# A change to a kernel

A Trainium2 kernel in raw Bass. Each change is traced through the code before it is run; then its result is given, and at the end why.

## The inputs

The reference program's inputs, by name, type and shape:

~~~text
x: float32 [4, 512, 256]
ctx_1024: float32 [4, 64, 256]
L0_attn_w_q: float32 [256, 256]
L0_attn_w_k: float32 [256, 256]
L0_attn_w_v: float32 [256, 256]
L0_attn_w_o: float32 [256, 256]
L0_xattn_wq: float32 [256, 256]
L0_xattn_bq: float32 [256]
L0_xattn_wk: float32 [256, 256]
L0_xattn_bk: float32 [256]
L0_xattn_wv: float32 [256, 256]
L0_xattn_bv: float32 [256]
L0_xattn_wo: float32 [256, 256]
L0_xattn_bo: float32 [256]
L0_ffn_router_w: float32 [8, 256]
L0_ffn_w1: float32 [8, 1024, 256]
L0_ffn_w2: float32 [8, 256, 1024]
~~~

## The kernel

This version passes the check below. Parts that the changes do not touch are left out, as marked.

~~~python
from contextlib import ExitStack
import concourse.bass as bass
from concourse import mybir
F32 = mybir.dt.float32
F32R = mybir.dt.float32r
BF16 = mybir.dt.bfloat16
I32 = mybir.dt.int32
U32 = mybir.dt.uint32
ALU = mybir.AluOpType
ACT = mybir.ActivationFunctionType
AX = mybir.AxisListType
P = 128
NB, S, D = 4, 512, 256
H, HD = 16, 16
SC = 64
T = NB * S
NT = T // P
QT = S // P
KD = D // P
NE, FF = 8, 1024
KF = FF // P
HG = 4
# ... lines 23 to 33 stand in the diff
Q_PART = (0, 0, 1, 1, 0, 2)
K_PART = (0, 1, 0, 1, 2, 0)
ROWS = HD * len(Q_PART)
MROWS = ROWS + 3
CAP = T // P
# ... lines 39 to 42 left out
def decoder_layer(nc, x, xT, ctxT, wqT, wkT, wvT, woT, xwq, xbq, xwk, xbk, xwv, xbv, xwo, xbo,
                  rwT, w1T, w2T, out):
    ctx = ExitStack()
    KB = 1024
    BASE = 16512
    R_CONST = BASE
    R_Q = R_CONST + 11 * KB + 768
    R_K = R_Q + 64 * KB
    R_V = R_K + 64 * KB
    R_O = R_V + 16 * KB
    R_P = R_O + 32 * KB
    R_END = R_P + 20 * KB
    assert R_END <= nc.sbuf_usable_end, (R_END, nc.sbuf_usable_end)
    place = {}
    def sb(name, cols, dt, region, rows=P):
        width = cols * (2 if dt == BF16 else 4)
        at = place.get(region, region)
        place[region] = at + (width + 31) // 32 * 32
        return nc.alloc_sbuf_tensor_at(name, [rows, cols], dt, offset=at)
    def sem(name):
        return ctx.enter_context(nc.semaphore(name))
    def ds(start, n):
        return slice(start, start + n) if isinstance(start, int) else bass.ds(start, n)
# ... lines 66 to 72 stand in the diff
    ltri = sb("ltri", P, BF16, R_CONST)
    onesb = sb("onesb", P, BF16, R_CONST)
    upto = sb("upto", NE * NE, F32, R_CONST, 1)
    first_row = sb("first_row", NE, F32, R_CONST)
    steps = sb("steps", CAP, F32, R_CONST, 1)
# ... lines 78 to 84 left out
    same = sb("same", QT * NE, F32, R_CONST)
# ... lines 86 to 89 left out
    more = sb("more", NE, F32, R_CONST)
# ... lines 91 to 97 left out
    ends = sb("ends", NE, F32, R_CONST, 1)
    wide = sb("wide", NSLOT * NE, F32, R_CONST, 1)
    wide2 = sb("wide2", NSLOT * NE, F32, R_CONST, 1)
    planf = [sb(f"planf{i}", NSLOT, F32, R_CONST, 1) for i in range(3)]
    plan = [sb(f"plan{i}", NSLOT, I32, R_CONST, 1) for i in range(2)]
# ... lines 103 to 118 stand in the diff
    xTb = [sb(f"xTb{b}", KD * S, F32, R_K) for b in range(NB)]
    assert place[R_K] <= R_K + 32 * KB
    oT = sb("oT", NB * NU * S, F32, R_O)
    probs = [sb(f"probs{i}", S, F32, R_P) for i in range(8)]
    Y_REG = R_K + 48 * KB
# ... lines 124 to 133 stand in the diff
    wo_s = sb("wo_s", wn, F32, LATE)
    xwk_s = sb("xwk_s", wn, F32, LATE)
    xwv_s = sb("xwv_s", wn, F32, LATE)
    ctx_s = sb("ctx_s", wn, F32, LATE)
    xwq_s = sb("xwq_s", wn, F32, LATE)
    xwo_s = sb("xwo_s", wn, F32, LATE)
    bv_s = sb("bv_s", D, F32, LATE, SC)
    bo_s = sb("bo_s", D, F32, LATE)
    rw_s = sb("rw_s", KD * NE, F32, LATE)
# ... lines 143 to 145 left out
    assert place[LATE] <= R_K + 48 * KB
    X_REG = R_K
    place[X_REG] = X_REG
    q2t = sb("q2t", KD * S, F32, X_REG)
    parts2 = sb("parts2", KD * 3 * S, BF16, X_REG)
    v2u = sb("v2u", H * VW, F32, X_REG)
    nmx2 = sb("nmx2", H * QT, F32, X_REG)
    mres2 = sb("mres2", H * QT, F32, X_REG)
    m32 = sb("m32", 3 * H * QT, BF16, X_REG)
    mT2 = sb("mT2", 2 * P, BF16, X_REG, 3 * 8 * QT)
    k2t = sb("k2t", KD * NB * SC, F32, X_REG)
    assert place[X_REG] <= X_REG + 16 * KB
    place[X_REG] = X_REG + 16 * KB
    v2all = sb("v2all", NB * D, F32, X_REG, SC)
    k2parts = sb("k2parts", KD * 3 * NB * SC, BF16, X_REG)
    k2st = sb("k2st", H * NB * SC, BF16, X_REG, MROWS)
    place[R_P] = R_P
    probs2 = [sb(f"probs2_{i}", S, F32, R_P) for i in range(8)]
    assert place[X_REG] <= LATE
    place[Y_REG] = Y_REG
    osb = [sb(f"osb{i}", D, F32, Y_REG) for i in range(2)]
    o2 = [sb(f"o2_{i}", D, F32, Y_REG) for i in range(2)]
    ybuf = [sb(f"ybuf{i}", D, F32, Y_REG) for i in range(QT)]
    xTs = sb("xTs", KD * S, F32, Y_REG)
    rec = [sb(f"rec{i}", H, F32, Y_REG) for i in range(2)]
    bst = [sb(f"bst{i}", 6, F32, Y_REG) for i in range(QT)]
    mv = sb("mv", 2 * QT, F32, Y_REG)
    ve = sb("ve", QT, F32, Y_REG)
    rstd = sb("rstd", QT, F32, Y_REG)
    assert place[Y_REG] <= R_K + 64 * KB
    EW = KF * D
    place[R_Q] = R_Q
    wexp = sb("wexp", NE * EW, F32, R_Q)
    place[R_O] = R_O
    w1c = [sb(f"w1c{i}", KD * FF, F32, R_O) for i in range(2)]
    hidT = [sb(f"hidT{i}", FF, F32, R_O) for i in range(2)]
    xt = [sb(f"xt{i}", D, F32, R_O) for i in range(2)]
    xtT = [sb(f"xtT{i}", D, F32, R_O) for i in range(2)]
    yw = [sb(f"yw{i}", D, F32, R_O) for i in range(2)]
    mt = sb("mt", 2 * NSLOT, F32, R_O)
    fst = [sb(f"fst{i}", 6, F32, R_O) for i in range(NT)]
    fmv = sb("fmv", 2 * NT, F32, R_O)
    fve = sb("fve", NT, F32, R_O)
    fnm = sb("fnm", NT, F32, R_O)
    frs = sb("frs", NT, F32, R_O)
    fmr = sb("fmr", NT, F32, R_O)
    assert place[R_O] <= R_P
    ps = ctx.enter_context(nc.psum_tensor("ps", [P, 8, 512], F32))
    scr2 = nc.dram_tensor("scr_q2", [NB, D, 3, S], BF16).ap()
# ... lines 195 to 198 left out
    s_w = [sem(f"w{n}_loaded") for n in "qkv"]
    s_pad = sem("pad_ready")
    s_padded = sem("metas_padded")
    s_late = sem("late_weights_loaded")
# ... lines 203 to 268 left out
    s_xt0 = sem("gather_buffers_cleared")
    s_fr = sem("final_rstd_ready")
    s_fn = sem("final_normed")
    s_fl = sem("final_normed_last")
    s_out = sem("output_stored")
# ... lines 274 to 290 stand in the diff
    s_mfree = sem("max_scores_used")
    s_mrow = [sem("max_rows_even_loaded"), sem("max_rows_odd_loaded")]
    s_e = sem("scores_ready")
    s_exp = sem("probs_ready")
    s_pv = sem("pv_done")
# ... lines 296 to 301 left out
        return mt[:, 2 * t + c:2 * t + c + 1]
    block = ctx.enter_context(nc.Block())
    def max_slot(w, k):
        turned = w if k >= TURN_AT else max(w - 1, 0)
        return TILES * w + k + turned
# ... lines 307 to 329 stand in the diff
        for hh in range(2):
            for r in range(3):
                queue.dma_start(qst[ROWS + r:ROWS + r + 1, ds(b * H * S + hh * H * S // 2, H * S // 2)]
                             .rearrange("p (a t) -> p a t", t=P),
                             mT2[8 * QT * r:8 * QT * (r + 1), hh * P:(hh + 1) * P]).then_inc(s_m2l, 16)
    @block.sync
    def _(sp):
        def load_x(b):
            sp.dma_start(xTb[b][:, :].rearrange("p (k n) -> p k n", k=KD),
                         xT.rearrange("(k p) n -> p k n", p=P)[:, :, b * S:(b + 1) * S]).then_inc(s_xT[b], 16)
        def load_w(w_s, w, s):
            sp.dma_start(w_s[:, :].rearrange("p (k n) -> p k n", k=KD), w.rearrange("(k p) n -> p k n", p=P)).then_inc(s, 16)
        load_w(wq_s, wqT, s_w[0])
        load_w(wk_s, wkT, s_w[1])
        load_w(wv_s, wvT, s_w[2])
        load_x(1)
# ... lines 346 to 351 stand in the diff
        def load_biases():
            for b_s, bias in ((bq_s, xbq), (bk_s, xbk)):
                sp.dma_start(b_s[:, :], bias[:, :]).then_inc(s_late, 16)
            for b_s, bias, rows in ((bv_s, xbv, SC), (bo_s, xbo, P)):
                sp.dma_start(b_s[:, :], bias.unsqueeze(0).to_broadcast([rows, D])).then_inc(s_late, 16)
        def load_ones():
            sp.wait_ge(s_const, 1)
# ... lines 359 to 388 stand in the diff
        sp.wait_ge(s_k2st, 16)
        for g, r in enumerate(K_PART):
            sp.dma_start(k2st[HD * g:HD * g + HD, :].rearrange("d (h t) -> d h t", h=H),
                         scrk2[:, r].rearrange("(h d) t -> d h t", d=HD)).then_inc(s_k2, 16)
        for b in range(NB):
# ... lines 394 to 400 left out
            for g, r in enumerate(Q_PART):
                sp.dma_start(qst[HD * g:HD * g + HD, ds(b * H * S, H * S)].rearrange("d (h t) -> d h t", h=H),
                             scr2[ds(b, 1), :, r].rearrange("b (h d) t -> d (b h) t", d=HD)).then_inc(s_q2l, 16)
# ... lines 404 to 448 left out
            sp.dma_start(out_v[:, QT * b:QT * (b + 1), :], xr_v[:, QT * b:QT * (b + 1), :]).then_inc(s_out, 16)
        sp.wait_ge(s_out, 16 * NB)
    @block.gpsimd
    def _(pool):
# ... lines 453 to 464 stand in the diff
        pool.tensor_copy(identb[:, :], identf[:, :]).then_inc(s_ident, 1)
        def copy(to, of):
            v = one[0:of.shape[0], :]
            for _ in of.shape[2:]:
# ... lines 469 to 483 stand in the diff
        def fill(ins):
            filled[0] += 1
            ins.then_inc(s_fill, 1)
        fill(pool.memset(halves[:, :], -0.5))
# ... lines 488 to 500 left out
        assert filled[0] == FILLED
# ... lines 502 to 504 left out
        def split_q2(b):
            pool.wait_ge(s_q2c[2], b + 1)
            p_v = parts2[:, :].rearrange("p (m r t) -> p m r t", m=KD, r=3)
            pool.tensor_tensor(p_v[:, :, 2, :], q2t[:, :].rearrange("p (m t) -> p m t", m=KD), p_v[:, :, 1, :],
                               ALU.subtract).then_inc(s_q2c[3], 1)
        pool.wait_ge(s_pv, NB * NU * QT)
# ... lines 511 to 522 left out
        def v2_batch(b):
            pool.wait_ge(s_pv2, QT * b)
            copy(v2u[0:SC, :].rearrange("p (h c) -> p h c", c=VW)[:, :, 0:HD],
                             v2all[:, ds(b * D, D)].rearrange("p (h d) -> p h d", d=HD)).then_inc(s_v2u, 1)
        def add_bias(b):
            v = xr[:, ds(b * QT * D, QT * D)].rearrange("p (t n) -> p t n", t=QT)
            pool.tensor_tensor(v, v, bo_s[:, :].unsqueeze(1).to_broadcast([P, QT, D]), ALU.add).then_inc(s_xb, 1)
        pool.wait_ge(s_v2, 1)
        pool.wait_ge(s_v2u, 10)
        pool.wait_ge(s_late, 16 * LATE_LOADS)
# ... lines 533 to 557 left out
        def checked():
            pool.reg_add(last_row, nothing, T - 1)
            return dict(bounds_check=last_row, oob_is_err=False)
        def gather(t):
            for group, (lo, hi) in enumerate(META_GROUPS):
# ... lines 563 to 569 left out
        def scatter(t):
# ... lines 571 to 573 left out
            pool.indirect_dma_start(acc, bass.IndirectOffsetOnAxis(slot_meta(t, 0).bitcast(U32), 0),
                                    yw[t % 2][:, :], None, **checked(),
                                    compute_op=ALU.add).then_inc(s_sc, 16)
# ... lines 577 to 585 left out
        for b in range(NB):
            sl = slice(QT * b, QT * (b + 1))
            pool.wait_ge(s_fv, 2 * (b + 1))
            pool.tensor_tensor(frs[:, sl], fve[:, sl], halves[:, 0:QT], ALU.pow).then_inc(s_fr, 1)
            pool.wait_ge(s_fr, b + 1)
            pool.tensor_tensor(fmr[:, sl], fnm[:, sl], frs[:, sl], ALU.mult).then_inc(s_fm, 1)
    @block.scalar
# ... lines 593 to 605 stand in the diff
                act.wait_ge(s_vones, 2)
            if half == 0 and b >= 2:
                act.wait_ge(s_pv, NU * QT * (b - 1))
            act.activation(vu[b % 2][:, :].rearrange("p (t h c) -> p t h c", t=QT, c=VW)[:, 2 * half:2 * half + 2, :, 0:HD],
# ... lines 610 to 618 stand in the diff
            if e % HG == 0 and e >= 8:
                act.wait_ge(s_pv, e // HG - 1)
            act.activation(probs[e % 8][:, :], ps[:, 3 + e % 3, :], ACT.Exp).then_inc(s_exp, 1)
            for b, name in projections_at(e):
                evict(b, name)
        def copy_o2(ph, n):
            act.wait_ge(s_tp2[ph], n + 1)
            act.activation(o2[n % 2][:, :], ps[:, 2 + n % 2, 0:D], ACT.Copy).then_inc(s_o2[ph], 1)
        def copy_xT(ph, b, pair):
            act.wait_ge(s_tp3[ph], 2 * b + pair + 1)
            act.activation(xTs[:, :].rearrange("p (k t) -> p k t", k=KD)[:, :, 2 * P * pair:2 * P * (pair + 1)],
                           ps[:, 6, :].rearrange("p (k t) -> p k t", k=KD), ACT.Copy).then_inc(s_xTs[ph], 1)
        q_v = parts2[:, :].rearrange("p (m r t) -> p m r t", m=KD, r=3)
        q2t_v = q2t[:, :].rearrange("p (m t) -> p m t", m=KD)
        def q2_out(b, m):
            act.wait_ge(s_q2, 2 * b + m + 1)
            act.wait_ge(s_q2c[3], b)
            act.activation(q2t[:, m * S:(m + 1) * S], ps[:, 7 - m, :], ACT.Identity, bias=bq4_s[:, m:m + 1],
                           scale=SCALE).then_inc(s_q2t, 1)
        def q2_part1(b):
            act.wait_ge(s_q2t, 2 * b + 2)
            act.wait_ge(s_q2st, 16 * b)
            act.activation(q_v[:, :, 0, :], q2t_v, ACT.Copy).then_inc(s_q2c[0], 1)
        def q2_part2(b):
            act.wait_ge(s_q2c[1], b + 1)
            act.activation(q_v[:, :, 1, :], q2t_v, ACT.Copy).then_inc(s_q2c[2], 1)
# ... lines 645 to 665 left out
        def exps2(b):
            for h in range(H):
                act.wait_ge(s_e2, H * b + h + 1)
                if h % HG == 0 and not (isinstance(b, int) and h < 8):
                    act.wait_ge(s_pv2, NU * b + h // HG - 1)
# ... lines 671 to 675 left out
        def store_x2(b):
            for k, dst in enumerate((x2d, acc)):
# ... lines 678 to 696 left out
        def copy_xtT(t, j):
            act.wait_ge(s_tpx, t + 1)
            act.activation(xtT[j % 2][:, :], ps[:, 6, 0:D], ACT.Copy).then_inc(s_xtT, 1)
# ... lines 700 to 716 left out
        for n in range(NT - QT):
            act.wait_ge(s_fm, n // QT + 1)
            act.activation(xr[:, n * D:(n + 1) * D], xr[:, n * D:(n + 1) * D], ACT.Identity, bias=fmr[:, n:n + 1],
                           scale=frs[:, n:n + 1]).then_inc(s_fn, 1)
    @block.vector
    def _(dve):
        def row_max(w, k):
            n, (qt, i) = max_slot(w, k), divmod(k, HG)
            dve.wait_ge(s_mready, n + 1)
            dve.tensor_reduce(nmx[w % 2][:, QT * i + qt:QT * i + qt + 1], ps[:, n % 3, :], AX.X, ALU.max,
                              negate=True).then_inc(s_mfree, 1)
        def max_T(w):
            n = turn_slot(w)
            dve.wait_ge(s_mready, n + 1)
            if w >= 2:
                dve.wait_ge(s_mrow[w % 2], 16 * HG * MAX_ROWS * (w // 2))
            dve.tensor_copy(mT_hi[w % 2][:, :], ps[0:TILES, n % 3, 0:P]).then_inc(s_mhi, 1)
            dve.wait_ge(s_mhi, w + 1)
            dve.tensor_tensor(mT_lo[w % 2][:, :], ps[0:TILES, n % 3, 0:P], mT_hi[w % 2][:, :], ALU.subtract).then_inc(s_mfree, 1)
        def maxima(t):
            w, k = divmod(t, TILES)
            if w < UNITS:
                row_max(w, k)
            if w > 0 and k == TURN_AT - 1 and w < UNITS:
# ... lines 741 to 773 stand in the diff
            dve.tensor_tensor(v2all[:, :].rearrange("p (b n) -> p b n", b=NB),
                              bank(0, 2)[0:SC, :].rearrange("p (b n) -> p b n", b=NB),
                              bv_s[:, :].unsqueeze(1).to_broadcast([SC, NB, D]), ALU.add).then_inc(s_v2, 1)
            dve.tensor_scalar(bq4_s[:, :], bq_s[:, :], SCALE, None, ALU.mult).then_inc(s_bq4, 1)
        def context_k():
            dve.wait_ge(s_c, 2)
            for m in range(KD):
                dve.tensor_scalar(k2t[:, m * NB * SC:(m + 1) * NB * SC], ps[:, 2, m * NB * SC:(m + 1) * NB * SC],
                                  bk_s[:, m:m + 1], None, ALU.add).then_inc(s_k2c[0], 1)
# ... lines 783 to 787 left out
            dve.tensor_tensor(k2t_v, k2t_v, k_v[:, :, 0, :], ALU.subtract).then_inc(s_k2c[2], 1)
            dve.wait_ge(s_k2c[2], 1)
            dve.tensor_copy(k_v[:, :, 1, :], k2t_v).then_inc(s_k2c[3], 1)
            dve.wait_ge(s_k2c[3], 1)
            dve.tensor_tensor(k_v[:, :, 2, :], k2t_v, k_v[:, :, 1, :], ALU.subtract).then_inc(s_k2c[4], 1)
# ... lines 793 to 805 stand in the diff
                o_out(e // TILES - 1)
            for b, name in projections_at(e):
                evict(b, name)
            if e == CONTEXT_V:
# ... lines 810 to 812 left out
        o_out(UNITS - 1)
        def norm_o(ph, n):
            o_v = ps[:, n % 2, :].rearrange("p (h c) -> p h c", c=VW)
            dve.wait_ge(s_tp1[ph], n + 1)
            dve.reciprocal(rec[n % 2][:, :].unsqueeze(2), o_v[:, :, HD:HD + 1]).then_inc(s_rec[ph], 1)
            dve.wait_ge(s_rec[ph], n + 1)
            dve.tensor_tensor(osb[n % 2][:, :].rearrange("p (h d) -> p h d", d=HD), o_v[:, :, 0:HD],
                              rec[n % 2][:, :].unsqueeze(2).to_broadcast([P, H, HD]), ALU.mult).then_inc(s_on[ph], 1)
        def add_residual(ph, n):
# ... lines 822 to 825 left out
            dve.tensor_tensor(ybuf[t][:, :], ps[:, 4 + n % 2, 0:D], xr[:, n * D:(n + 1) * D], ALU.add).then_inc(s_y[ph], 1)
# ... lines 827 to 830 left out
            if t == QT - 1:
                dve.wait_ge(s_mv[ph], n + 1)
                dve.tensor_scalar(ve[:, :], mv[:, :].rearrange("p (t c) -> p t c", c=2)[:, :, 1], EPS, None,
                                  ALU.add).then_inc(s_ve[ph], 1)
        def normalise(ph, b):
            dve.wait_ge(s_rstd[ph], b + 1)
            for t in range(QT):
                n = QT * b + t
                dve.tensor_scalar(xr[:, n * D:(n + 1) * D], ybuf[t][:, :], mv[:, 2 * t:2 * t + 1], rstd[:, t:t + 1],
                                  ALU.subtract, ALU.mult).then_inc(s_xn[ph], 1)
# ... lines 841 to 853 left out
        def q2_rest(b):
            dve.wait_ge(s_q2c[0], b + 1)
            q2t_v = q2t[:, :].rearrange("p (m t) -> p m t", m=KD)
            dve.tensor_tensor(q2t_v, q2t_v, parts2[:, :].rearrange("p (m r t) -> p m r t", m=KD, r=3)[:, :, 0, :],
                              ALU.subtract).then_inc(s_q2c[1], 1)
# ... lines 859 to 869 left out
        def max2_parts(b):
# ... lines 871 to 877 left out
            dve.tensor_tensor(v(mres2), v(nmx2), out3[:, :, 0, :], ALU.subtract).then_inc(s_m2s, 1)
# ... lines 879 to 881 left out
            dve.tensor_tensor(out3[:, :, 2, :], v(mres2), out3[:, :, 1, :], ALU.subtract).then_inc(s_m2p, 1)
        def max2_T(b, at=6):
            dve.wait_ge(s_m2t, b + 1)
            dve.wait_ge(s_m2l, 96 * b)
            dve.tensor_copy(mT2[:, :], ps[:, at, :].bitcast(BF16)[0:3 * 8 * QT, 0:2 * P]).then_inc(s_m2c, 1)
        def o2_out(b, g):
            dve.wait_ge(s_pv2, NU * b + g + 1)
            dve.tensor_copy(oT[:, ds((NU * b + g) * S, S)], ps[:, 7, :]).then_inc(s_oev2, 1)
# ... lines 890 to 946 left out
        def slots(b):
# ... lines 948 to 955 left out
            with nc.allow_low_precision(reason="row numbers are whole"):
                dve.tensor_reduce(slot[b % 2][:, :], prod[:, :].rearrange("p (a e) -> p a e", e=NE), AX.X, ALU.add).then_inc(s_slot, 1)
# ... lines 958 to 986 left out
        plan_step(dve.tensor_tensor(w3, cnt[:, :].unsqueeze(2).to_broadcast([1, NE, CAP]),
                                    steps[:, :].unsqueeze(1).to_broadcast([1, NE, CAP]), ALU.is_gt))
        plan_step(dve.tensor_reduce(ntile[:, :], w3, AX.X, ALU.add))
        plan_step(dve.tensor_tensor(w2, upto[:, :].rearrange("p (e j) -> p e j", j=NE),
                                    ntile[:, :].unsqueeze(1).to_broadcast([1, NE, NE]), ALU.mult))
        plan_step(dve.tensor_reduce(ends[:, :], w2, AX.X, ALU.add))
        plan_step(dve.tensor_scalar(spare[:, :], ntile[:, :], -1.0, float(CAP), ALU.mult, ALU.add))
        plan_step(dve.tensor_tensor(wt, numbers[:, :].unsqueeze(2).to_broadcast(tne),
                                    ends[:, :].unsqueeze(1).to_broadcast(tne), ALU.is_ge))
        plan_step(dve.tensor_reduce(planf[0][:, :], wt, AX.X, ALU.add))
        plan_step(dve.tensor_scalar(planf[0][:, :], planf[0][:, :], float(NE - 1), None, ALU.min))
        plan_step(dve.tensor_copy(plan[0][:, :], planf[0][:, :]))
        plan_step(dve.tensor_tensor(wt2, wt, spare[:, :].unsqueeze(1).to_broadcast(tne), ALU.mult))
        plan_step(dve.tensor_reduce(planf[1][:, :], wt2, AX.X, ALU.add))
        plan_step(dve.tensor_tensor(planf[1][:, :], planf[1][:, :], numbers[:, :], ALU.add))
        plan_step(dve.tensor_scalar(planf[2][:, :], planf[1][:, :], float(PAD_BLOCK), float(P), ALU.min, ALU.mult))
        dve.tensor_copy(plan[1][:, :], planf[2][:, :]).then_inc(s_planned, 1)
        def weigh(t):
# ... lines 1005 to 1007 left out
            dve.tensor_scalar(yw[t % 2][:, :], ps[:, 4 + t % 2, 0:D], slot_meta(t, 1), None, ALU.mult).then_inc(s_yw, 1)
        dve.wait_ge(s_planned, 1)
        for group, (lo, hi) in enumerate(META_GROUPS):
# ... lines 1011 to 1013 left out
        for b in range(NB):
            tiles = range(QT * b, QT * (b + 1))
            sl = slice(QT * b, QT * (b + 1))
# ... lines 1017 to 1024 left out
            dve.tensor_scalar(fve[:, sl], var, EPS, None, ALU.add).then_inc(s_fv, 1)
            dve.tensor_scalar(fnm[:, sl], mean, -1.0, None, ALU.mult).then_inc(s_fv, 1)
        dve.wait_ge(s_fm, NB)
        for n in range(NT - QT, NT):
            dve.tensor_scalar(xr[:, n * D:(n + 1) * D], xr[:, n * D:(n + 1) * D], frs[:, n:n + 1], fmr[:, n:n + 1],
                              ALU.mult, ALU.add).then_inc(s_fl, 1)
    @block.tensor
    def _(pe):
# ... lines 1033 to 1046 stand in the diff
            pe.matmul(ps[0:TILES, n % 3, 0:P], nmx[w % 2][:, :], identf[:, :], start=True, stop=True).then_inc(s_mready, 1)
        def maxima(t):
            w, k = divmod(t, TILES)
            if w < UNITS:
                max_tile(w, k)
            if w > 0 and k == TURN_AT - 1 and w < UNITS:
                max_turn(w - 1)
            if t == UNITS * TILES - 1:
                max_turn(w)
        def project(b, name):
# ... lines 1057 to 1076 stand in the diff
                        mm = pe.matmul(ps[:, at, t * D:(t + 1) * D], xTb[b][:, k * S + (2 * i + t) * P:k * S + (2 * i + t + 1) * P],
                                       wv_s[:, k * D:(k + 1) * D], start=(k == 0), stop=(k == KD - 1))
            mm.then_inc(s_proj, 1)
        def exp_tile(e):
# ... lines 1081 to 1093 stand in the diff
            if kt == 0:
                pe.wait_ge(s_oev, u)
            if u % NU == 0 and kt % 2 == 0:
                pe.wait_ge(s_vev, 2 * b + kt // 2 + 1)
            pe.wait_ge(s_exp, HG * (g + 1))
            for i in range(HG):
                at = (kt * H + u % NU * HG + i) * VW
                mm = pe.matmul(ps[VW * i:VW * (i + 1), 7, :], vu[b % 2][:, at:at + VW], probs[g % 2 * HG + i][:, :],
                               start=(kt == 0), stop=(kt == QT - 1))
            mm.then_inc(s_pv, 1)
        def context_v():
            pe.wait_ge(s_late, 16 * LATE_LOADS)
            pe.wait_ge(s_mfree, LAST_SLOT + 1)
            for b in range(NB):
                for k in range(KD):
                    mm = pe.matmul(ps[0:SC, b // 2, (b % 2) * D:(b % 2 + 1) * D],
                                   ctx_s[:, k * NB * SC + b * SC:k * NB * SC + (b + 1) * SC],
                                   xwv_s[:, k * D:(k + 1) * D], start=(k == 0), stop=(k == KD - 1))
            mm.then_inc(s_c, 1)
        def context_k():
            for m in range(KD):
                for k in range(KD):
# ... lines 1116 to 1130 stand in the diff
            maxima(e + LEAD)
            if e % HG == 1 and e >= HG:
                pv(e // HG - 1)
            for b, name in projections_at(e):
                project(b, name)
# ... lines 1136 to 1139 left out
        pv(UNITS * QT - 1)
        pe.wait_ge(s_oev, UNITS)
        def turn_o(ph, n):
            if n >= 2:
                pe.wait_ge(s_on[ph], n - 1)
            for g in range(NU):
                mm = pe.transpose(ps[:, n % 2, g * P:(g + 1) * P],
                                  oT[:, (n // QT * NU + g) * S + n % QT * P:(n // QT * NU + g) * S + (n % QT + 1) * P],
                                  identf[:, :])
            mm.then_inc(s_tp1[ph], 1)
        def turn_back(ph, n):
# ... lines 1151 to 1153 left out
            for k in range(KD):
                mm = pe.transpose(ps[:, 2 + n % 2, k * P:(k + 1) * P], osb[n % 2][:, k * P:(k + 1) * P], identf[:, :])
            mm.then_inc(s_tp2[ph], 1)
        def out_proj(ph, n):
# ... lines 1158 to 1160 left out
            for k in range(KD):
                mm = pe.matmul(ps[:, 4 + n % 2, 0:D], o2[n % 2][:, k * P:(k + 1) * P],
                               (wo_s, xwo_s)[ph][:, k * D:(k + 1) * D], start=(k == 0), stop=(k == KD - 1))
            mm.then_inc(s_op[ph], 1)
        def turn_x(ph, b, pair):
            pe.wait_ge(s_xn[ph], QT * b + 2 * pair + 2)
            if pair == 1:
                pe.wait_ge(s_xTs[ph], 2 * b + 1)
            for i in range(2):
                n = QT * b + 2 * pair + i
                for k in range(KD):
                    mm = pe.transpose(ps[:, 6, k * 2 * P + i * P:k * 2 * P + (i + 1) * P],
                                      xr[:, n * D + k * P:n * D + (k + 1) * P], identf[:, :])
            mm.then_inc(s_tp3[ph], 1)
# ... lines 1175 to 1184 left out
        def q2_proj(b, m):
            pe.wait_ge(s_xTs[0], 2 * b + 2)
            pe.wait_ge(s_q2t, 2 * b)
            for k in range(KD):
                mm = pe.matmul(ps[:, 7 - m, :], xwq_s[:, k * D + m * P:k * D + (m + 1) * P],
                               xTs[:, k * S:(k + 1) * S], start=(k == 0), stop=(k == KD - 1))
            mm.then_inc(s_q2, 1)
# ... lines 1192 to 1197 left out
        def max2_tile(b, t):
# ... lines 1199 to 1201 left out
            for h in range(H):
                mm = pe.matmul(ps[:, slot + h // 8, (h % 8) * SC:(h % 8 + 1) * SC],
                               qst[0:ROWS, ds((b * H + h) * S + t * P, P)],
                               k2st[0:ROWS, ds((h * NB + b) * SC, SC)], start=True, stop=True)
            mm.then_inc(s_m2r, 1)
        def max2_turn(b, at=6):
            pe.wait_ge(s_m2p, b + 1)
            pe.wait_ge(s_m2c, b)
            for g in range(2):
                mm = pe.transpose(ps[:, at, :].bitcast(BF16)[0:3 * 8 * QT, g * P:(g + 1) * P],
                                  m32[:, g * 3 * 8 * QT:(g + 1) * 3 * 8 * QT], identb[:, :])
            mm.then_inc(s_m2t, 1)
        def exp2_tile(b, h):
            if h >= 2:
                pe.wait_ge(s_exp2, H * b + h - 1)
            pe.matmul(ps[0:SC, 4 + h % 2, :], k2st[0:MROWS, ds((h * NB + b) * SC, SC)],
                      qst[0:MROWS, ds((b * H + h) * S, S)], start=True, stop=True).then_inc(s_e2, 1)
        def pv2(b, g):
            pe.wait_ge(s_exp2, H * b + HG * (g + 1))
            pe.wait_ge(s_oev2, NU * b + g + 1)
            for h in range(HG * g, HG * (g + 1)):
                mm = pe.matmul(ps[VW * (h % HG):VW * (h % HG + 1), 7, :], v2u[:, h * VW:(h + 1) * VW],
                               probs2[h % 8][:, :], start=True, stop=True)
            mm.then_inc(s_pv2, 1)
# ... lines 1226 to 1276 left out
        def logits(b, tiles):
# ... lines 1278 to 1280 left out
            for t in tiles:
                for k in range(KD):
                    mm = pe.matmul(ps[:, 7, t * NE:(t + 1) * NE], xTs[:, k * S + t * P:k * S + (t + 1) * P],
                                   rw_s[:, k * NE:(k + 1) * NE], start=(k == 0), stop=(k == KD - 1))
            if tiles[-1] == QT - 1:
                mm.then_inc(s_lg, 1)
        def positions(b):
            pe.wait_ge(s_rt, RT * b + SEL_STEP)
            at = 64
# ... lines 1290 to 1293 left out
            pe.matmul(ps[:, 7, at:at + QT * NE].rearrange("p (t e) -> p t e", e=NE), onesb[:, :],
                      base[:, :].unsqueeze(1).to_broadcast([P, QT, NE]), start=False, stop=True).then_inc(s_pos, 1)
        pe.wait_ge(s_fill, FILLED)
        pe.wait_ge(s_oev2, NB * NU + 1)
# ... lines 1298 to 1304 left out
        def turn_tile(t, j, turn):
# ... lines 1306 to 1308 left out
            for k in range(KD):
                mm = pe.transpose(ps[:, 6, k * P:(k + 1) * P], xt[j % 2][:, k * P:(k + 1) * P], identf[:, :])
            mm.then_inc(s_tpx, 1)
        def hidden(t, j, turn):
# ... lines 1313 to 1316 left out
            for f in range(KF):
                for k in range(KD):
                    mm = pe.matmul(ps[:, 2 * (j % 2) + f // 4, f % 4 * P:(f % 4 + 1) * P],
                                   w1c[j % 2][:, k * FF + f * P:k * FF + (f + 1) * P], xtT[j % 2][:, k * P:(k + 1) * P],
                                   start=(k == 0), stop=(k == KD - 1))
            mm.then_inc(s_mm1, 1)
        def expert_out(t, j):
# ... lines 1324 to 1327 left out
            for f in range(KF):
                mm = pe.matmul(ps[:, 4 + j % 2, 0:D], hidT[j % 2][:, f * P:(f + 1) * P],
                               wexp[:, ds(e * EW + f * D, D)], start=(f == 0), stop=(f == KF - 1))
            mm.then_inc(s_mm2, 1)
# ... lines 1332 to 1351 left out
def kernel(x, ctx_1024, L0_attn_w_q, L0_attn_w_k, L0_attn_w_v, L0_attn_w_o, L0_xattn_wq, L0_xattn_bq, L0_xattn_wk,
# ... lines 1353 to 1357 left out
    rows = x.reshape(T, D)
# ... lines 1359 to 1375 left out
~~~

## The check

Each version is built for the chip and then run in the instruction-level simulator with its race detector on. The run must end, and the outputs must be finite and agree with the reference within bounds. A version can fail by a data race, a semaphore race, a deadlock, NaN or inf, wrong values, a read of memory that it has not written, or a refusal by the build. The simulator fills memory that was never written with NaN and refuses most reads of bytes that still belong to an earlier tile.

## Change 1, to the kernel above

~~~diff
--- before.py
+++ after.py
@@ -23,11 +23,15 @@
 NU = H // HG
 UNITS = NB * NU
 TILES = HG * QT
-LEAD = 26
+LEAD = 25
 TURN_AT = 3
-HIGHS = 2 * HD
+Q_BLOCKS = ("high", "low", "high")
+K_BLOCKS = ("high", "high", "low")
+TERMS = HD * len(Q_BLOCKS)
 MAX_ROWS = 2
-PROJECTIONS = ("q0", "k0", "q1", "k1", "v0", "q2", "k2", "v1", "q3", "k3")
+HALF = P // 2
+STACKED = 16 * 2 * len(Q_BLOCKS) * HG
+PROJECTIONS = ("q0", "k0", "v0", "q1", "k1", "v1")
 VW = 32
 SCALE = HD ** -0.5
 EPS = 1e-5
@@ -66,7 +70,6 @@
     identf = sb("identf", P, F32, R_CONST)
     identb = sb("identb", P, BF16, R_CONST)
     onesrc = sb("onesrc", 512, BF16, R_CONST, 3)
-    onesr = sb("onesr", S // HG, F32, R_CONST, HG)
     one = sb("one", 1, F32, R_CONST)
     ahead = sb("ahead", 3, F32, R_CONST)
     halves = sb("halves", NT, F32, R_CONST)
@@ -103,16 +106,13 @@
     nmx = [sb(f"nmx{i}", TILES, F32, R_CONST) for i in range(2)]
     mT_hi = [sb(f"mT_hi{i}", P, F32R, R_CONST, TILES) for i in range(2)]
     mT_lo = [sb(f"mT_lo{i}", P, F32R, R_CONST, TILES) for i in range(2)]
-    halfsum = sb("halfsum", 2 * HG, F32, R_CONST)
-    half = sb("half", 2, F32, R_CONST)
-    sign = sb("sign", 1, F32, R_CONST)
-    not_low = sb("not_low", 1, F32, R_CONST)
-    quarter = sb("quarter", 1, F32, R_CONST)
     assert place[R_CONST] <= R_Q
-    qa, qb, ka, kb = ([sb(f"{n}{i}", S, F32R, R_Q) for i in range(2 * NU)] for n in ("qa", "qb", "ka", "kb"))
+    qs, ks = ([sb(f"{n}{i}", H // 2 * S, F32R, R_Q) for i in range(2)] for n in ("q_stack", "k_stack"))
     assert place[R_Q] <= R_K
     place[R_Q] = R_Q
     qst = sb("qst", NB * H * S, BF16, R_Q, MROWS)
+    staged = {(n, m): sb(f"{n}{m}", S, F32R, R_V) for n in ("q_high", "q_low", "k_high", "k_low") for m in range(KD)}
+    assert place[R_V] <= R_O
     vu = [None, None]
     for i in (1, 0):
         vu[i] = sb(f"vu{i}", QT * H * VW, F32, R_K)
@@ -124,10 +124,8 @@
     wq_s = sb("wq_s", KD * D, F32, Y_REG)
     wk_s = sb("wk_s", KD * D, F32, Y_REG)
     wv_s = sb("wv_s", KD * D, F32, Y_REG)
-    wqd = sb("wqd", KD * NU * P, F32, Y_REG)
-    wkd = sb("wkd", KD * NU * P, F32, Y_REG)
-    assert place[Y_REG] <= R_V
     wn = D * KD
+    place[R_V] = R_V
     xr = sb("xr", NT * D, F32, R_V)
     LATE = R_K + 32 * KB
     place[LATE] = LATE
@@ -274,17 +272,12 @@
     s_xT = [sem(f"xT_loaded_{b}") for b in range(NB)]
     s_ident = sem("ident_ready")
     s_const = sem("const_ready")
-    s_half = sem("half_sums_ready")
-    s_sign = sem("row_signs_ready")
-    s_wd0 = sem("first_unit_columns_doubled")
-    s_wd = sem("other_columns_doubled")
     s_vones = sem("v_ones_set")
     s_proj = sem("proj_ready")
-    s_qb = sem("q_high_ready")
-    s_ka = sem("k_high_ready")
-    s_qa = sem("q_both_ready")
-    s_kb = sem("k_low_ready")
-    s_one = [sem(f"ones_rows_loaded_{u}") for u in range(NU)]
+    s_kones = [sem(f"stack_ones_set_{i}") for i in range(2)]
+    s_high = {n: sem(f"{n}_high_ready") for n in "qk"}
+    s_low = {n: sem(f"{n}_low_ready") for n in "qk"}
+    s_stack = [sem(f"unit_{u}_stacked") for u in range(NU)]
     s_vev = sem("v_half_ready")
     s_mhi = sem("max_high_ready")
     s_mready = sem("max_scores_ready")
@@ -307,23 +300,18 @@
     def turn_slot(w):
         return TILES * (w + 1) + w + (TURN_AT if w + 1 < UNITS else 0)
     LAST_SLOT = turn_slot(UNITS - 1)
-    FIRST_BANKS = {"q0": 6, "k0": 3, "q1": 4, "k1": 5, "v0": 7, "q2": 3, "k2": 4, "v1": 6, "q3": 6, "k3": 6}
+    FIRST_BANKS = {"q0": 6, "k0": 3, "v0": 7, "q1": 4, "k1": 5, "v1": 6}
     def proj_bank(b, name):
         return FIRST_BANKS[name] if b == 0 else 6
     def proj_number(b, name):
         return len(PROJECTIONS) * b + PROJECTIONS.index(name)
     LATE_LOADS = 1 + 6 + 4
     CONTEXT_V, CONTEXT_K = UNITS * TILES - 14, UNITS * TILES - 6
-    PROLOGUE = {1: "q1", 4: "k1", 8: "v0", 12: "q2", 16: "k2"}
-    FIRST_BATCH_AT = {2: "v1", 6: "q3", 11: "k3"}
-    NEXT_BATCH_AT = [dict(zip(at, PROJECTIONS)) for at in
-                     ((15, 20, 25, 30, 35, 41, 46, 51, 57, 62), (3, 9, 17, 23, 29, 35, 41, 47, 53, 59))]
+    NEXT_BATCH_AT = {5: "q0", 12: "k0", 23: "v0", 33: "q1", 41: "k1", 52: "v1"}
     def projections_at(e):
         b, at = divmod(e, NU * TILES)
-        if b == 0 and at in FIRST_BATCH_AT:
-            return ((0, FIRST_BATCH_AT[at]),)
-        if b + 1 < NB and at in NEXT_BATCH_AT[b > 0]:
-            return ((b + 1, NEXT_BATCH_AT[b > 0][at]),)
+        if b + 1 < NB and at in NEXT_BATCH_AT:
+            return ((b + 1, NEXT_BATCH_AT[at]),)
         return ()
     def max2_rows(queue, b):
         queue.wait_ge(s_m2c, b + 1)
@@ -346,6 +334,9 @@
         sp.wait_ge(s_pad, 1)
         sp.dma_start(metas.rearrange("(p a) c -> p (a c)", p=P), pad_meta[:, :]).then_inc(s_padded, 16)
         def load_residual(b):
+            if b == 0:
+                for u in range(NU):
+                    sp.wait_ge(s_stack[u], STACKED * NB)
             sl = slice(QT * b, QT * (b + 1))
             sp.dma_start(xr[:, :].rearrange("p (n d) -> p n d", d=D)[:, sl, :],
                          x.rearrange("(n p) d -> p n d", p=P)[:, sl, :]).then_inc(s_xr[b], 16)
@@ -359,30 +350,40 @@
             sp.wait_ge(s_proj, len(PROJECTIONS) * NB)
             sp.dma_start(k2st[ROWS:MROWS, :].rearrange("p (a b) -> p a b", b=512),
                          onesrc[:, :].unsqueeze(1).to_broadcast([3, H * NB * SC // 512, 512])).then_inc(s_k2, 16)
-        def ones_rows(u):
-            sp.wait_ge(s_kb, u + 1)
-            for r in range(HD, HD + MAX_ROWS):
-                sp.dma_start(kb[u % (2 * NU)][r:P:HIGHS, :].bitcast(F32).rearrange("p (a t) -> p a t", a=HG),
-                             onesr[:, :].unsqueeze(1).to_broadcast([HG, HG, S // HG])).then_inc(s_one[u % NU], 16)
+        def stack(b, n, m):
+            sp.wait_ge(s_high[n], KD * b + m + 1)
+            sp.wait_ge(s_low[n], KD * b + m + 1)
+            for h in range(2 * HG):
+                pair = HG * m + h // 2
+                for g, part in enumerate(Q_BLOCKS if n == "q" else K_BLOCKS):
+                    at = HALF * (h % 2) + HD * g
+                    sp.dma_start((qs, ks)[n == "k"][b % 2][at:at + HD, pair * S:(pair + 1) * S].bitcast(F32),
+                                 staged[f"{n}_{part}", m][HD * h:HD * (h + 1), :].bitcast(F32)).then_inc(s_stack[2 * m + h // HG], 16)
         def max_rows(w):
             sp.wait_ge(s_mfree, turn_slot(w) + 1)
-            for r, m in ((HD, mT_hi), (HD + 1, mT_lo)):
+            for r, m in ((TERMS, mT_hi), (TERMS + 1, mT_lo)):
                 for i in range(HG):
-                    sp.dma_start(qb[w % (2 * NU)][HIGHS * i + r:HIGHS * i + r + 1, :].bitcast(F32).rearrange("p (a t) -> p a t", t=P),
+                    at, pair = HALF * (i % 2) + r, w % NU * 2 + i // 2
+                    sp.dma_start(qs[w // NU % 2][at:at + 1, pair * S:(pair + 1) * S].bitcast(F32).rearrange("p (a t) -> p a t", t=P),
                                  m[w % 2][QT * i:QT * (i + 1), :].bitcast(F32)).then_inc(s_mrow[w % 2], 16)
-        BEHIND_ROWS = {0: lambda: load_x(2), 1: lambda: load_x(3), 2: lambda: load_w(wo_s, woT, s_late),
-                       4: lambda: load_w(xwk_s, xwk, s_late), 5: lambda: load_w(xwv_s, xwv, s_late),
-                       6: lambda: load_w(ctx_s, ctxT, s_late), 7: lambda: load_w(xwq_s, xwq, s_late),
-                       8: lambda: load_w(xwo_s, xwo, s_late), 9: lambda: load_w(rw_s, rwT, s_late), 10: load_biases,
-                       11: lambda: load_residual(0), 12: lambda: load_residual(1), 13: lambda: load_residual(2),
-                       14: lambda: load_residual(3), 15: load_ones}
-        ones_rows(0)
+        STACKS_BEHIND = {0: ("q", 0), 1: ("k", 0), 2: ("q", 1), 3: ("k", 1)}
+        LOADS_BEHIND = {0: lambda: load_x(2), 1: lambda: load_x(3), 2: lambda: load_w(wo_s, woT, s_late),
+                        4: lambda: load_w(xwk_s, xwk, s_late), 5: lambda: load_w(xwv_s, xwv, s_late),
+                        6: lambda: load_w(ctx_s, ctxT, s_late), 7: lambda: load_w(xwq_s, xwq, s_late),
+                        8: lambda: load_w(xwo_s, xwo, s_late), 9: lambda: load_w(rw_s, rwT, s_late), 10: load_biases,
+                        12: lambda: load_residual(0), 13: lambda: load_residual(1), 14: lambda: load_residual(2),
+                        15: lambda: (load_residual(3), load_ones())}
+        sp.wait_ge(s_kones[0], 2)
+        for n, m in STACKS_BEHIND.values():
+            stack(0, n, m)
         for w in range(UNITS):
-            if w + 1 < UNITS:
-                ones_rows(w + 1)
             max_rows(w)
-            if w in BEHIND_ROWS:
-                BEHIND_ROWS[w]()
+            if w == 0:
+                sp.wait_ge(s_kones[1], 2)
+            if w // NU + 1 < NB:
+                stack(w // NU + 1, *STACKS_BEHIND[w % NU])
+            if w in LOADS_BEHIND:
+                LOADS_BEHIND[w]()
         sp.wait_ge(s_k2c[4], 1)
         sp.dma_start(scrk2.rearrange("(m p) r t -> p m (r t)", p=P),
                      k2parts[:, :].rearrange("p (m a) -> p m a", m=KD)).then_inc(s_k2st, 16)
@@ -453,12 +454,10 @@
         pool.memset(identf[:, :], 0.0).then_inc(s_ident, 1)
         pool.memset(onesrc[:, :], 1.0).then_inc(s_const, 1)
         pool.memset(one[:, :], 1.0).then_inc(s_const, 1)
-        pool.memset(quarter[:, :], SCALE).then_inc(s_const, 1)
-        pool.memset(onesr[:, :], 1.0).then_inc(s_const, 1)
         pool.memset(ahead[:, 1:2], 0.0).then_inc(s_oev2, 1)
         pool.memset(ahead[:, 2:3], 0.0).then_inc(s_const, 1)
         pool.wait_ge(s_ident, 1)
-        pool.wait_ge(s_const, 4)
+        pool.wait_ge(s_const, 2)
         pool.affine_select(out=identf[:, :], in_=identf[:, :], compare_op=ALU.not_equal, fill=1.0, base=0,
                            pattern=[[-1, P]], channel_multiplier=1).then_inc(s_ident, 1)
         pool.wait_ge(s_ident, 2)
@@ -469,15 +468,14 @@
                 v = v.unsqueeze(1)
             return pool.tensor_tensor(to, of, v.to_broadcast(list(of.shape)), ALU.mult)
         pad_v = pad_meta[:, :].rearrange("p (a c) -> p a c", c=2)
+        pool.wait_ge(s_ident, 3)
+        for n, at in enumerate((HALF // 2, HALF + HALF // 2)):
+            if n > 0:
+                pool.wait_ge(s_kones[1], n)
+            pool.memset(ks[1][at:at + HALF // 2, :].bitcast(F32), 1.0).then_inc(s_kones[1], 1)
+        pool.wait_ge(s_kones[1], 2)
         pool.memset(pad_v[:, :, 1], 0.0)
         pool.memset(pad_v[:, :, 0].bitcast(I32), NO_TOKEN).then_inc(s_pad, 1)
-        for n, (w_s, wd) in enumerate(((wq_s, wqd), (wk_s, wkd))):
-            pool.wait_ge(s_w[n], 16)
-            for k in range(KD):
-                v = w_s[:, k * D + HG * HD:(k + 1) * D].rearrange("p (h d) -> p h d", d=HD).unsqueeze(2).to_broadcast([P, H - HG, 2, HD])
-                pool.tensor_tensor(wd[:, k * NU * P + P:(k + 1) * NU * P].rearrange("p (h r d) -> p h r d", r=2, d=HD), v,
-                                   (quarter, one)[n][:, :].unsqueeze(1).unsqueeze(1).to_broadcast([P, H - HG, 2, HD]),
-                                   ALU.mult).then_inc(s_wd, 1)
         for i in range(2):
             pool.memset(vu[i][:, :], 1.0).then_inc(s_vones, 1)
         filled = [0]
@@ -593,13 +591,14 @@
     def _(act):
         act.dma_start(xTb[0][:, :].rearrange("p (k n) -> p k n", k=KD),
                       xT.rearrange("(k p) n -> p k n", p=P)[:, :, 0:S]).then_inc(s_xT[0], 16)
-        def q_high(b, u, name):
+        def high(b, m, name):
+            n = name[0]
             act.wait_ge(s_proj, proj_number(b, name) + 1)
-            act.activation(qb[(NU * b + u) % (2 * NU)][:, :], ps[:, proj_bank(b, name), :], ACT.Copy).then_inc(s_qb, 1)
-        def k_high(b, u, name):
-            act.wait_ge(s_proj, proj_number(b, name) + 1)
-            act.activation(ka[(NU * b + u) % (2 * NU)][:, :], ps[:, proj_bank(b, name), :], ACT.Identity,
-                           scale=sign[:, 0:1]).then_inc(s_ka, 1)
+            if b > 0:
+                for u in (2 * m, 2 * m + 1):
+                    act.wait_ge(s_stack[u], STACKED * b)
+            act.activation(staged[f"{n}_high", m][:, :], ps[:, proj_bank(b, name), :], ACT.Copy,
+                           scale=SCALE if n == "q" else 1.0).then_inc(s_high[n], 1)
         def v_units(b, half, name):
             act.wait_ge(s_proj, proj_number(b, name) + 1)
             if b == 0 and half == 0:
@@ -610,9 +609,8 @@
                            ps[:, proj_bank(b, name), :].rearrange("p (t h d) -> p t h d", t=2, d=HD),
                            ACT.Copy).then_inc(s_vev, 1)
         def evict(b, name):
-            {"q": q_high, "k": k_high, "v": v_units}[name[0]](b, int(name[1]), name)
-        act.wait_ge(s_sign, 2)
-        for name in ("q0", "k0", *PROLOGUE.values()):
+            {"q": high, "k": high, "v": v_units}[name[0]](b, int(name[1]), name)
+        for name in PROJECTIONS:
             evict(0, name)
         for e in range(UNITS * TILES):
             act.wait_ge(s_e, e + 1)
@@ -741,33 +739,14 @@
                 max_T(w - 1)
             if t == UNITS * TILES - 1:
                 max_T(w)
-        def q_both(b, u, name):
-            n = NU * b + u
-            dve.wait_ge(s_qb, n + 1)
-            dve.scalar_tensor_tensor(out=qa[n % (2 * NU)][:, :], in0=ps[:, proj_bank(b, name), :], scalar=not_low[:, 0:1],
-                                     in1=qb[n % (2 * NU)][:, :], op0=ALU.mult, op1=ALU.add).then_inc(s_qa, 1)
-        def k_low(b, u, name):
-            n = NU * b + u
-            dve.wait_ge(s_ka, n + 1)
-            dve.tensor_tensor(kb[n % (2 * NU)][:, :], ps[:, proj_bank(b, name), :], ka[n % (2 * NU)][:, :],
-                              ALU.subtract).then_inc(s_kb, 1)
         def evict(b, name):
-            if name[0] in "qk":
-                {"q": q_both, "k": k_low}[name[0]](b, int(name[1]), name)
-        for n, (w_s, wd) in enumerate(((wq_s, wqd), (wk_s, wkd))):
-            dve.wait_ge(s_w[n], 16)
-            for k in range(KD):
-                v = w_s[:, k * D:k * D + HG * HD].rearrange("p (h d) -> p h d", d=HD).unsqueeze(2).to_broadcast([P, HG, 2, HD])
-                dve.tensor_scalar(wd[:, k * NU * P:k * NU * P + P].rearrange("p (h r d) -> p h r d", r=2, d=HD), v,
-                                  (SCALE, 1.0)[n], None, ALU.mult).then_inc(s_wd0, 1)
-            if n == 0:
-                dve.wait_ge(s_ident, 2)
-                dve.tensor_reduce(halfsum[:, :], identf[:, :].rearrange("p (a d) -> p a d", d=HD), AX.X, ALU.add).then_inc(s_half, 1)
-                dve.wait_ge(s_half, 1)
-                dve.tensor_reduce(half[:, :], halfsum[:, :].rearrange("p (i j) -> p j i", j=2), AX.X, ALU.add).then_inc(s_half, 1)
-                dve.wait_ge(s_half, 2)
-                dve.tensor_tensor(sign[:, :], half[:, 0:1], half[:, 1:2], ALU.subtract).then_inc(s_sign, 1)
-                dve.tensor_scalar(not_low[:, :], half[:, 1:2], -1.0, None, ALU.mult).then_inc(s_sign, 1)
+            n, m = name[0], int(name[1])
+            if n == "v":
+                return
+            dve.wait_ge(s_high[n], KD * b + m + 1)
+            dve.scalar_tensor_tensor(out=staged[f"{n}_low", m][:, :], in0=ps[:, proj_bank(b, name), :],
+                                     scalar=SCALE if n == "q" else 1.0, in1=staged[f"{n}_high", m][:, :],
+                                     op0=ALU.mult, op1=ALU.subtract).then_inc(s_low[n], 1)
         def context_v():
             dve.wait_ge(s_c, 1)
             dve.wait_ge(s_late, 16 * LATE_LOADS)
@@ -793,13 +772,12 @@
         def o_out(u):
             dve.wait_ge(s_pv, QT * (u + 1))
             dve.tensor_copy(oT[:, u * S:(u + 1) * S], ps[:, 7, :]).then_inc(s_oev, 1)
-        dve.wait_ge(s_sign, 2)
-        evict(0, "q0")
-        evict(0, "k0")
+        for at in (HALF // 2, HALF + HALF // 2):
+            dve.memset(ks[0][at:at + HALF // 2, :].bitcast(F32), 1.0).then_inc(s_kones[0], 1)
+        for name in PROJECTIONS:
+            evict(0, name)
         for t in range(LEAD):
             maxima(t)
-            if t in PROLOGUE:
-                evict(0, PROLOGUE[t])
         for e in range(UNITS * TILES):
             maxima(e + LEAD)
             if e % TILES == 1 and e >= TILES:
@@ -1033,14 +1011,13 @@
         def max_tile(w, k):
             n, (qt, i) = max_slot(w, k), divmod(k, HG)
             if k == 0:
-                pe.wait_ge(s_qa, w + 1)
-                pe.wait_ge(s_kb, w + 1)
+                pe.wait_ge(s_stack[w % NU], STACKED * (w // NU + 1))
             if n >= 3:
                 pe.wait_ge(s_mfree, n - 2)
-            u, both, highs = w % (2 * NU), slice(HIGHS * i, HIGHS * (i + 1)), slice(HIGHS * i, HIGHS * i + HD)
-            pe.matmul(ps[:, n % 3, :], qa[u][both, qt * P:(qt + 1) * P], ka[u][both, :], start=True, stop=False)
-            pe.matmul(ps[:, n % 3, :], qb[u][highs, qt * P:(qt + 1) * P], kb[u][highs, :], start=False,
-                      stop=True).then_inc(s_mready, 1)
+            b, pair = w // NU % 2, w % NU * 2 + i // 2
+            rows = slice(HALF * (i % 2), HALF * (i % 2) + TERMS)
+            pe.matmul(ps[:, n % 3, :], qs[b][rows, pair * S + qt * P:pair * S + (qt + 1) * P],
+                      ks[b][rows, pair * S:(pair + 1) * S], start=True, stop=True).then_inc(s_mready, 1)
         def max_turn(w):
             n = turn_slot(w)
             pe.wait_ge(s_mfree, max(max_slot(w, TILES - 1) + 1, n - 2))
@@ -1057,20 +1034,19 @@
             at, n, i = proj_bank(b, name), PROJECTIONS.index(name), int(name[1])
             if n == 0:
                 pe.wait_ge(s_xT[b], 16)
-            if b > 0 or name in ("q2", "k2", "v1", "q3", "k3"):
-                before = {"q2": "k0", "k2": "q1", "v1": "q0"}.get(name) if b == 0 else None
-                before = before or PROJECTIONS[n - 1]
-                s, per = {"q": (s_qa, NU), "k": (s_kb, NU), "v": (s_vev, 2)}[before[0]]
-                pe.wait_ge(s, per * (b if n > 0 else b - 1) + int(before[1]) + 1)
+            if b > 0 or name == "v1":
+                before = "q0" if b == 0 else PROJECTIONS[n - 1]
+                s = s_vev if before[0] == "v" else s_low[before[0]]
+                pe.wait_ge(s, KD * (b if n > 0 else b - 1) + int(before[1]) + 1)
             if name[0] in "qk":
-                wd = (wqd, wkd)[name[0] == "k"]
-                if b == 0:
-                    pe.wait_ge(*((s_wd0, 2 * KD if name == "k0" else KD) if i == 0 else (s_wd, 2 * KD)))
+                w_s = (wq_s, wk_s)[name[0] == "k"]
+                if b == 0 and i == 0:
+                    pe.wait_ge(s_w[name[0] == "k"], 16)
                 for k in range(KD):
-                    mm = pe.matmul(ps[:, at, :], wd[:, (k * NU + i) * P:(k * NU + i + 1) * P],
+                    mm = pe.matmul(ps[:, at, :], w_s[:, k * D + i * P:k * D + (i + 1) * P],
                                    xTb[b][:, k * S:(k + 1) * S], start=(k == 0), stop=(k == KD - 1))
             else:
-                if b == 0:
+                if b == 0 and i == 0:
                     pe.wait_ge(s_w[2], 16)
                 for t in range(2):
                     for k in range(KD):
@@ -1081,13 +1057,12 @@
             u, (kt, i) = e // TILES, divmod(e % TILES, HG)
             if e % TILES == 0:
                 pe.wait_ge(s_mrow[u % 2], 16 * HG * MAX_ROWS * (u // 2 + 1))
-                pe.wait_ge(s_one[u % NU], 16 * MAX_ROWS * (u // NU + 1))
             if e >= 3:
                 pe.wait_ge(s_exp, e - 2)
-            w, both, more = u % (2 * NU), slice(HIGHS * i, HIGHS * (i + 1)), slice(HIGHS * i, HIGHS * i + HD + MAX_ROWS)
-            pe.matmul(ps[:, 3 + e % 3, :], ka[w][both, kt * P:(kt + 1) * P], qa[w][both, :], start=True, stop=False)
-            pe.matmul(ps[:, 3 + e % 3, :], kb[w][more, kt * P:(kt + 1) * P], qb[w][more, :], start=False,
-                      stop=True).then_inc(s_e, 1)
+            b, pair = u // NU % 2, u % NU * 2 + i // 2
+            rows = slice(HALF * (i % 2), HALF * (i % 2) + TERMS + MAX_ROWS)
+            pe.matmul(ps[:, 3 + e % 3, :], ks[b][rows, pair * S + kt * P:pair * S + (kt + 1) * P],
+                      qs[b][rows, pair * S:(pair + 1) * S], start=True, stop=True).then_inc(s_e, 1)
         def pv(g):
             u, kt = divmod(g, QT)
             b = u // NU
@@ -1116,15 +1091,13 @@
                     mm = pe.matmul(ps[:, 2, m * NB * SC:(m + 1) * NB * SC], xwk_s[:, k * D + m * P:k * D + (m + 1) * P],
                                    ctx_s[:, k * NB * SC:(k + 1) * NB * SC], start=(k == 0), stop=(k == KD - 1))
             mm.then_inc(s_c, 1)
-        project(0, "q0")
-        project(0, "k0")
+        for name in PROJECTIONS:
+            project(0, name)
         pe.wait_ge(s_ident, 3)
         for t in range(LEAD):
             maxima(t)
-            if t in PROLOGUE:
-                project(0, PROLOGUE[t])
-        pe.wait_ge(s_qa, 3)
-        pe.wait_ge(s_kb, 3)
+        for n in "qk":
+            pe.wait_ge(s_low[n], KD)
         pe.wait_ge(s_vev, 1)
         for e in range(UNITS * TILES):
             exp_tile(e)
~~~

### Trace

1. The diff, in order.
- Constants: `LEAD` 26→25, `TERMS`=48, `HALF`=64, `STACKED`=16·2·3·4=384, six `PROJECTIONS`.
- Constant tiles `onesr`, `halfsum`, `half`, `sign`, `not_low`, `quarter` go.
- `qs`, `ks` (two each) replace `qa`..`kb` in `R_Q`. Eight `staged` tiles go in `R_V`, under `xr`. `wqd`, `wkd` go.
- Semaphores: `s_kones`, `s_high`, `s_low`, `s_stack` replace seven others.
- New projection schedule and banks.
- SP: `stack`, new row addresses, `load_residual(0)` waits.
- Pool: `s_const` wait 4→2, `ks[1]` memsets, weight doubling gone.
- ACT `high`; DVE low part and `ks[0]` memsets; PE single matmuls and new waits.

2. Space. `qs` and `ks` are each 8·512·4 = 16 KiB, four of them 64 KiB, exactly `R_K - R_Q`. `staged` is 8·2 KiB = 16 KiB, exactly `R_O - R_V`; both asserts use `<=`. `R_CONST` and `Y_REG` shrink. `place[R_V] = R_V` puts `xr` over `staged`; step 8 takes that up.

3. Layout and arithmetic. In `stack(b, n, m)`, head h of eight lands at pair `4m + h//2`, partition `64(h%2) + 16g`. Head 5 of m=0 goes to pair 2, partition 64. Unit 1 with i=1 reads pair `1*2+0` = 2, rows 64..111: same place. Blocks give high·high + low·high + high·low. `high` scales q by 0.25, and the DVE forms `ps*SCALE - high`, so both parts carry the scale. For exp, rows 48 and 49 hold the hi and lo maxima in `qs` and ones in `ks`. Right for both halves, since 64+48=112 lies in the 96..127 memset.

4. Is every read row written? `max_tile` reads rows 0..47 of a half, all three blocks. `exp_tile` reads 0..49; 48 and 49 of `ks` come from the memsets, those of `qs` from `max_rows`. The memset also covers rows 32..47, which `stack` writes. `sp.wait_ge(s_kones[0], 2)` precedes `stack(0, ...)`, and `s_kones[1]` is awaited at w=0 before `stack(1, ...)`. Later batches never touch 48 and 49 of `ks`. Closed.

5. Semaphore counts. One `stack` gives each of two units 4·3·16 = 192; q plus k give 384 = `STACKED`. Can batch 1 increments help meet the batch 0 wait? `stack(1,"q",0)` is issued after `max_rows(0)`, which waits `turn_slot(0)+1` = 20. Slots 16..18 are unit 1's first tiles, whose PE wait already saw `s_stack[1] >= 384`. At w=2 the turn is slot 16·3+2+3=53, after unit 3's first tiles. So m=1 is covered too. The pattern repeats at w=4 and w=8. No mixed wait.

6. Reuse of `qs[0]` by batch 2. `stack(2,"q",0)` comes after turn 4, at t=82, which is e=57. PE has issued exps 0..57 before it, and the Trainium skill's page on TensorE says matmuls complete in program order. Units 0 and 1 end at e=31. At w=6 the turn is t=114, e=89, beyond 63, so units 2 and 3 are finished. For batch 3, w=8 gives t=146, e=121, beyond unit 5's 95. `max_rows(8)` overwrites rows 48 and 49 of unit 0, also long finished, while `max_tile` reads only other partitions. Closed.

7. Reuse of `staged`. ACT `high(b, m)` waits both units of m at 384·b, meaning every q and k DMA of that m in the previous batch has landed. The DVE low write waits `s_high` after that. SP reads after `s_high` and `s_low` at `2b+m+1`. Closed by `act.wait_ge(s_stack[u], STACKED * b)`.

8. `xr` over `staged`. The last stack is `stack(3,"k",1)` at w=11; `load_residual(0)` is at w=12 and waits all four `s_stack` at 1536. The later residual loads are on SP behind that wait. The overlay is ordered.

9. Can SP's in-order queue stall everything? At w=0 it blocks for q0 of batch 1, projected at e=5; `max_rows(1)` is needed at e=16. At w=1 it needs turn 1 (t=34, e=9) and k0 at e=12; `max_rows(2)` is needed at e=32. At w=2: turn 2 at e=25, q1 at e=33, next need e=48. At w=3: turn 3 at t=66, e=41, and k1 at e=41; next need e=64. Max unit 4 starts at t=64, e=39, and requires only the m=0 stacks, issued by w=1. Unit 6 starts at e=71, after w=3. Last stack: w=11, turn at t=194, e=169, k1 of batch 3 at e=169; unit 14 starts at e=199 and `max_rows(12)` is needed at e=192. `max_T(3)` at e=41 needs `max_rows(1)`, free since e=5. No cycle.

10. PE, ACT and DVE prologue. Banks are 6, 3, 7, 4, 5, then 6 for v1, which waits `s_low["q"] >= 1`. DVE's first eviction gives this after ACT's. ACT stops at v0 for `s_vones` 2; Pool's path to it waits on `s_ident`, `s_const` and `s_kones[1]`, all its own increments. SP's `s_pad` wait is met by Pool likewise. PE issues v1's wait behind all other projections, so nothing circles. Before exps use banks 3..5, PE waits both `s_low` at 2; bank 7 is released by `s_vev >= 1`.

11. Bank 6 in later batches. q0 of batch 1 waits `s_vev >= 2·0+1+1` = 2; k0 waits `s_low["q"] >= 3`; v0 waits `s_low["k"] >= 3`; q1 waits `s_vev >= 3`; k1 waits `s_low["q"] >= 4`; v1 waits `s_low["k"] >= 4`. q0 of batch 2 waits `s_vev >= 4`. Each low follows its high, so both readers have left the bank. `vu[0]` of batch 2 waits `s_pv >= 16`, issued at e=65, before the eviction at e=87.

12. Row tiles. Odd and even heads use rows from 64 and from 0. The PSUM page of the Trainium skill warns against two row tiles writing one bank at once. Consecutive max slots use banks n%3, and slot n waits `s_mfree` n−2, so slot n−3's bank was evacuated. Exp banks 3+e%3 wait `s_exp` e−2. No overlap.

13. Operand legality. The DVE `scalar_tensor_tensor` has one PSUM and one SBUF input; memsets start at 32 and 96; matmul starts are 0 and 64 with 48 or 50 rows. DMAs copy through F32 views on both sides, so there is no cast. `ACT.Copy` gets an immediate scale; the Trainium skill says an ACTIVATE takes a scale as immediate, and bias is absent.

14. Removed and renumbered waits. `s_const` now gets three increments: `onesrc`, `one`, `ahead[:, 2:3]`; Pool's wait of 2 covers the first two, and `load_ones` needs 1. `s_sign`, `s_wd` and `s_one` disappear with their waits in the printed lines. Left-out lines might wait on `s_const`; that cannot be decided here. `load_ones` waits `s_proj >= 24`, matching six projections in four batches, before `k2st` overlays `xTb`.

15. `LEAD` 25. Turn 0 at t=18 is in the prologue; turn w+1 comes at e = 16w+9, before exp unit w+1. The last maxima is at e=230, before `CONTEXT_V` = 242. It holds.

16. Weighing. No fault was met. The riskiest new access is the DMA into `qs[0]`/`ks[0]` for batch 2 while attention still runs; `sp.wait_ge(s_mfree, turn_slot(w) + 1)` orders it behind the old reads. What remains is the unseen lines and the builder's view of the scaled Copy. The forecast is a pass.

Verdict before the run: it passes the check (chance of passing: 87 in 100).

### Result

The version passed the check.

## Why change 1 passed

A near version failed with a data race:

~~~text
RaceCondition: Serialization hazard (Pool instruction with Q7 core 2 writing SBUF partitions 32-47 then Pool instruction with Q7 core 0 writing SBUF partitions 32-47): the earlier instruction is Pool instruction #7 and engine Pool is only synchronized with Pool instructions through #4 when the current instruction issues; two Q7 cores both reading, or both writing, the same 16 SBUF partitions at the same time can corrupt data and hang the Pool engine (seen on trn2 hardware). Make the Pool engine wait for the earlier instruction's completion before it issues the current one.
Earlier instruction:
[cut]
~~~

From that version to this one:

~~~diff
--- before.py
+++ after.py
@@ -275,5 +275,5 @@
     s_vones = sem("v_ones_set")
     s_proj = sem("proj_ready")
-    s_kones = sem("stack_ones_set")
+    s_kones = [sem(f"stack_ones_set_{i}") for i in range(2)]
     s_high = {n: sem(f"{n}_high_ready") for n in "qk"}
     s_low = {n: sem(f"{n}_low_ready") for n in "qk"}
@@ -374,9 +374,11 @@
                         12: lambda: load_residual(0), 13: lambda: load_residual(1), 14: lambda: load_residual(2),
                         15: lambda: (load_residual(3), load_ones())}
-        sp.wait_ge(s_kones, 4)
+        sp.wait_ge(s_kones[0], 2)
         for n, m in STACKS_BEHIND.values():
             stack(0, n, m)
         for w in range(UNITS):
             max_rows(w)
+            if w == 0:
+                sp.wait_ge(s_kones[1], 2)
             if w // NU + 1 < NB:
                 stack(w // NU + 1, *STACKS_BEHIND[w % NU])
@@ -453,7 +455,4 @@
         pool.memset(onesrc[:, :], 1.0).then_inc(s_const, 1)
         pool.memset(one[:, :], 1.0).then_inc(s_const, 1)
-        for i in range(2):
-            for at in (HALF // 2, HALF + HALF // 2):
-                pool.memset(ks[i][at:at + HALF // 2, :].bitcast(F32), 1.0).then_inc(s_kones, 1)
         pool.memset(ahead[:, 1:2], 0.0).then_inc(s_oev2, 1)
         pool.memset(ahead[:, 2:3], 0.0).then_inc(s_const, 1)
@@ -470,4 +469,10 @@
             return pool.tensor_tensor(to, of, v.to_broadcast(list(of.shape)), ALU.mult)
         pad_v = pad_meta[:, :].rearrange("p (a c) -> p a c", c=2)
+        pool.wait_ge(s_ident, 3)
+        for n, at in enumerate((HALF // 2, HALF + HALF // 2)):
+            if n > 0:
+                pool.wait_ge(s_kones[1], n)
+            pool.memset(ks[1][at:at + HALF // 2, :].bitcast(F32), 1.0).then_inc(s_kones[1], 1)
+        pool.wait_ge(s_kones[1], 2)
         pool.memset(pad_v[:, :, 1], 0.0)
         pool.memset(pad_v[:, :, 0].bitcast(I32), NO_TOKEN).then_inc(s_pad, 1)
@@ -768,4 +773,6 @@
             dve.wait_ge(s_pv, QT * (u + 1))
             dve.tensor_copy(oT[:, u * S:(u + 1) * S], ps[:, 7, :]).then_inc(s_oev, 1)
+        for at in (HALF // 2, HALF + HALF // 2):
+            dve.memset(ks[0][at:at + HALF // 2, :].bitcast(F32), 1.0).then_inc(s_kones[0], 1)
         for name in PROJECTIONS:
             evict(0, name)
~~~

The weakest place is Pool's ones memsets, whose operands start at partitions 32 and 96. The settled fact is that Q7 cores count from the operand's start partition. Core 0 therefore writes 32-47 of `ks[1][at:at + HALF // 2, :]` at `at` 32, while core 2 writes those partitions in an operand that starts at 0. The GPSIMD page adds that consecutive Pool instructions are no barrier between cores.

`pool.wait_ge(s_ident, 3)` holds both memsets until `identb` is copied, the last Pool instruction before them. `pool.wait_ge(s_kones[1], n)` separates the two, and `pool.wait_ge(s_kones[1], 2)` holds back the `pad_v` memset.

The near version issued four such memsets directly after `pool.memset(one[:, :], 1.0)`, with no wait. Its message names core 2 and then core 0 writing 32-47, with Pool synchronised only through #4 against an earlier #7. The likely pair is the `one` memset and the first `ks[0]` memset at 32. The rule comes from the message.

Here the `ks[0]` fill runs on `dve.memset`, away from the Q7 cores. SP's waits on `s_kones[0]` and `s_kones[1]` still put the fills before the stacks that overwrite part of them.

On a chip. No chip run of this version is shown, and a pass in the simulator leaves that open.

The trace in hindsight. The forecast was right, but no step tested the Q7 cores against the shifted memsets. Step 13 lists starts of 32 and 96, and step 10 uses Pool's waits only to rule out a deadlock.

Step 9 is false in "free since e=5": `max_rows(1)` also waits `turn_slot(1) + 1`. That turn is at t=34, so e=9; it still precedes e=41. Step 1 miscounts the replaced semaphores: the diff removes nine names (`s_half`, `s_sign`, `s_wd0`, `s_wd`, `s_qb`, `s_ka`, `s_qa`, `s_kb`, `s_one`), not seven. The formula in step 15 fails for the last turn, which comes at t=255, so e=230 and not 233; it still precedes exp unit 15 at e=240.

Steps 5 to 8 rightly close the counts and the reuse of `qs`, `ks`, `staged` and `xr`. Step 16 ranks the `qs[0]`/`ks[0]` reuse as riskiest, but the near run failed at the Pool memsets. Step 14 left open unseen waits on `s_const`, and step 16 the scaled Copy; the pass settles both for the check.

To carry over. When a Pool instruction is added whose operand starts above partition 0, map its Q7 cores from that start and look for a completion wait or an explicit drain between it and each earlier or later Pool instruction in which another core also reads, or also writes, the same 16 partitions.
